# A change to a kernel

A Trainium2 kernel in Tile. Each change is traced through the code before it is run; then its result is given, and at the end why.

## The inputs

The reference program's inputs, by name, type and shape:

~~~text
L0_attn_u: float32 [2, 1024, 128]
L0_attn_W_in: float32 [772, 128]
L0_attn_conv_w: float32 [512, 4]
L0_attn_conv_b: float32 [512]
L0_attn_dt_bias: float32 [4]
L0_attn_A_log: float32 [4]
L0_attn_D: float32 [4]
L0_attn_norm_weight: float32 [256]
L0_attn_W_out: float32 [128, 256]
L0_ffn_w1: float32 [8, 128, 64]
L0_ffn_b1: float32 [8, 64]
L0_ffn_w2: float32 [8, 64, 128]
L0_ffn_b2: float32 [8, 128]
L0_ffn_centroids: float32 [8, 128]
L0_ffn_w_route: float32 [8, 128]
L1_attn_Wq: float32 [128, 128]
L1_attn_Wk: float32 [128, 128]
L1_attn_Wv: float32 [128, 128]
L1_attn_Wb: float32 [128]
L1_attn_ln_g: float32 [128]
L1_attn_ln_b: float32 [128]
L1_ffn_router_w: float32 [8, 128]
L1_ffn_experts_bias: float32 [8]
L1_ffn_w1: float32 [8, 128, 256]
L1_ffn_w3: float32 [8, 128, 256]
L1_ffn_w2: float32 [8, 256, 128]
L1_ffn_sw1: float32 [1, 128, 256]
L1_ffn_sw3: float32 [1, 128, 256]
L1_ffn_sw2: float32 [1, 256, 128]
L2_attn_ln_g: float32 [128]
L2_attn_ln_b: float32 [128]
L2_attn_w_qkv: float32 [128, 384]
L2_attn_b_qkv: float32 [384]
L2_attn_w_gate: float32 [128, 128]
L2_attn_b_gate: float32 [128]
L2_attn_w_proj: float32 [128, 128]
L2_attn_b_proj: float32 [128]
L2_ffn_norm1_w: float32 [128]
L2_ffn_Wq: float32 [128, 128]
L2_ffn_Wk: float32 [128, 32]
L2_ffn_Wv: float32 [128, 32]
L2_ffn_Wo: float32 [128, 128]
L2_ffn_norm2_w: float32 [128]
L2_ffn_router_w: float32 [128, 8]
L2_ffn_router_b: float32 [8]
L2_ffn_W1: float32 [8, 128, 512]
L2_ffn_b1: float32 [8, 512]
L2_ffn_W2: float32 [8, 128, 512]
L2_ffn_b2: float32 [8, 512]
L2_ffn_W3: float32 [8, 512, 128]
L2_ffn_b3: float32 [8, 128]
L3_attn_norm_w: float32 [128]
L3_attn_op_w: float32 [128, 128]
L3_attn_op_b: float32 [128]
L3_attn_f_in_w: float32 [514, 64]
L3_attn_f_conv_w: float32 [384, 4]
L3_attn_f_conv_b: float32 [384]
L3_attn_f_dt_bias: float32 [2]
L3_attn_f_A_log: float32 [2]
L3_attn_f_D: float32 [2]
L3_attn_f_gnorm_w: float32 [128]
L3_attn_f_outp_w: float32 [64, 128]
L3_attn_b_in_w: float32 [514, 64]
L3_attn_b_conv_w: float32 [384, 4]
L3_attn_b_conv_b: float32 [384]
L3_attn_b_dt_bias: float32 [2]
L3_attn_b_A_log: float32 [2]
L3_attn_b_D: float32 [2]
L3_attn_b_gnorm_w: float32 [128]
L3_attn_b_outp_w: float32 [64, 128]
L3_ffn_router_w: float32 [16, 128]
L3_ffn_router_bias: float32 [16]
L3_ffn_up_proj: float32 [16, 128, 64]
L3_ffn_gate_proj: float32 [16, 128, 64]
L3_ffn_down_proj: float32 [16, 64, 128]
L3_ffn_sh_gate: float32 [128, 128]
L3_ffn_sh_up: float32 [128, 128]
L3_ffn_sh_down: float32 [128, 128]
~~~

## The kernel

This version passes the check below. Parts that the changes do not touch are left out, as marked.

~~~python
from contextlib import ExitStack
import numpy as np
import concourse.bacc as bacc
import concourse.bass as bass
import concourse.tile as tile
from concourse import mybir
from concourse.bass_utils import run_bass_kernel_spmd
F32 = mybir.dt.float32
F32R = mybir.dt.float32r
I32 = mybir.dt.int32
AF = mybir.ActivationFunctionType
ALU = mybir.AluOpType
AX = mybir.AxisListType
PSUM = bass.MemoryType.PSUM
DRAM = bass.MemoryType.DRAM
P = 128
NB, SEQ = 2, 1024
T = NB * SEQ
NT = T // P
TPB = SEQ // P
G = 4
NG = NT // G
LATE = [b * NG // NB + n for n in range(NG // NB) for b in range(NB)]
BIG = 1e30
def blocks_of(rows, E):
    return (2 * T + E * (rows - 1)) // rows
MOST = max(r // P * blocks_of(r, E) for r, E in ((P, 8), (2 * P, 8), (P, 16)))
class Pack:
    def __init__(self):
        self.parts, self.at, self.n = [], {}, 0
    def add(self, name, a):
        a = np.asarray(a)
        rows, dims = a.shape[0], a.shape[1:]
        flat = np.zeros((P, int(np.prod(dims))), np.float32)
        flat[:rows] = a.reshape(rows, -1)
        self.at[name] = (rows, self.n, dims)
# ... lines 37 to 40 left out
class View:
    def __init__(self, t, pack):
        self.t, self.at = t, pack.at
    def __getitem__(self, name):
        rows, off, dims = self.at[name]
        n = int(np.prod(dims))
        ap = self.t[:rows, off : off + n]
# ... lines 48 to 126 left out
def pack_l2(i):
# ... lines 128 to 136 left out
    half = P // 2
    theta = f(1.0) / f(10000.0) ** (np.arange(half, dtype=f) / f(half))
    ang = np.arange(SEQ, dtype=f)[:, None] * theta[None, :].astype(f)
    ang = ang.astype(f).reshape(TPB, P, half).transpose(1, 0, 2)
# ... lines 141 to 173 left out
def pack_l3(i):
# ... lines 175 to 182 left out
    for d in "fb":
        k.add(d + "cb", per_channel(i[f"L3_attn_{d}_conv_b"], 3))
        for n in ("dt_bias", "A_log"):
            k.add(d + n, rows_to_all(i[f"L3_attn_{d}_{n}"]))
# ... lines 187 to 211 left out
class Kern:
    def __init__(self, tc, c):
        self.tc, self.nc, self.c = tc, tc.nc, c
        self.turn = 0
    def copy(self, out, in_):
        self.turn += 1
        if self.turn % 2:
            self.nc.scalar.copy(out, in_)
        else:
            self.nc.vector.tensor_copy(out, in_)
    def mm(self, out, lhsT, rhs, start=True, stop=True):
        self.nc.tensor.matmul(out, lhsT=lhsT, rhs=rhs, start=start, stop=stop)
    def to_feature_major(self, ps, src, dst, g):
        pt = ps.tile([P, G, P], F32, name="tp", tag="ps")
        for j in range(G):
            self.nc.tensor.transpose(pt[:, j, :], src(g * G + j), self.c["ident"])
        self.copy(dst[:, g * G * P : (g + 1) * G * P], pt.rearrange("p a b -> p (a b)"))
    def rsqrt(self, out, in_, mul, eps):
        nc = self.nc
# ... lines 231 to 237 stand in the diff
        for j in range(n):
# ... lines 239 to 252 stand in the diff
        if xs is not None:
            keep_rows(self, xs, xn, g)
        self.to_feature_major(ps, lambda i: xn[:, i, :], self.xT, g)
        self.mean_squares(self.ms[:, g * G : (g + 1) * G], mv, rs)
    def sumsq(self, pool, out, in_):
        junk = pool.tile([P, in_.free_size()], F32, name="junk", tag="junk", bufs=2)
        self.nc.scalar.activation(junk, in_, AF.Square, accum_out=out)
    def softplus(self, pool, out, x, shape):
        nc = self.nc
        t = lambda n: pool.tile(shape, F32, name="sp" + n, tag="sp" + n)
        e, s, s2, q = t("e"), t("s"), t("s2"), t("q")
        nc.vector.scalar_tensor_tensor(e, x, -1.0, x, ALU.mult, ALU.min)
        nc.scalar.activation(e, e, AF.Exp)
        nc.vector.tensor_scalar_add(s, e, 2.0)
        nc.vector.reciprocal(s, s)
        nc.vector.tensor_mul(s, s, e)
        nc.vector.tensor_mul(s2, s, s)
        nc.vector.tensor_scalar_mul(q, s2, 1.0 / 17.0)
        for k in (15, 13, 11, 9, 7, 5, 3):
            nc.vector.scalar_tensor_tensor(q, q, 1.0 / k, s2, ALU.add, ALU.mult)
        nc.vector.scalar_tensor_tensor(q, q, 1.0, s, ALU.add, ALU.mult)
        nc.vector.tensor_scalar_max(out, x, 0.0)
        nc.vector.scalar_tensor_tensor(out, q, 2.0, out, ALU.mult, ALU.add)
    def top2(self, pool, lg, E):
# ... lines 277 to 280 left out
        for n in range(2):
# ... lines 282 to 289 left out
            if n == 0:
                rest = pool.tile(big, F32, name="rrest", tag="rrest")
                nc.vector.scalar_tensor_tensor(rest, hot, -3e38, cur, ALU.mult, ALU.add)
# ... lines 293 to 304 left out
    def logits(self, pool, ps, xT, w, bias, E):
        pl = ps.tile([P, NT, E], F32, name="plg", tag="ps")
        for i in range(NT):
            self.mm(pl[:, i, :], xT[:, i * P : (i + 1) * P], w)
# ... lines 309 to 311 left out
    def add_scaled(self, acc, i, out, w):
        self.nc.vector.scalar_tensor_tensor(acc[:, i, :], out, w, acc[:, i, :], ALU.mult, ALU.add)
class StateSpace:
    def __init__(self, K, pool, ps, parts):
        self.K, self.pool, self.ps, self.parts = K, pool, ps, parts
        for k, m in enumerate(parts):
            m["state"], m["halo"], m["front"], m["key"] = {}, {}, {}, k
    def steps(self, dt):
        K, pool, ps, parts = self.K, self.pool, self.ps, self.parts
# ... lines 321 to 334 left out
        for k, m in enumerate(parts):
            na = tile(f"na{k}", [P, H])
            nc.scalar.activation(na, m["A_log"], AF.Exp)
            nc.vector.scalar_tensor_tensor(dA[:, k], dt[:, k], -1.0, na.unsqueeze(1).to_broadcast([P, NT, H]), ALU.mult, ALU.mult)
# ... lines 339 to 343 left out
    def stacked(self, units):
        K, ps = self.K, self.ps
        nc = K.nc
        W = G * P
        made = []
        for m, b, n in units:
            nx = m["H"] // 2
            tile = lambda name, shape, bufs=2: self.pool.tile(shape, F32, name="u" + name, tag="u" + name, bufs=bufs)
            xs, sz = tile("xs", [P, nx + 2, W]), tile("sz", [P, nx, W])
# ... lines 353 to 355 left out
            made.append((m, xs, sz, [X[:, b, l0 + near : l0 + near + W], X[:, b, l0 + far : l0 + far + W]]))
            m["front"][b, n] = xs, sz
        for k in range(nx + 2):
            for m, xs, sz, cols in made:
# ... lines 360 to 362 left out
                nc.scalar.activation(xs[:, k, :], px, AF.Silu, bias=m["cb"][:, k : k + 1])
        for k in range(nx):
            banks = []
            for m, xs, sz, cols in made:
# ... lines 367 to 369 left out
            for (m, xs, sz, cols), pz in zip(made, banks):
                nc.scalar.activation(sz[:, k, :], pz, AF.Silu)
    def front(self, units, busy=False):
        nc, K, ps = self.K.nc, self.K, self.ps
        pool = nc.vector if busy else nc.gpsimd
        W = G * P
        tl = lambda a, j: a[:, j * P : (j + 1) * P]
        made = []
        for m, b, n in units:
            nx = m["H"] // 2
            tile = lambda name, shape, bufs=2: self.pool.tile(shape, F32, name="u" + name, tag="u" + name, bufs=bufs)
            xr, xs, sz = tile("xr", [P, nx + 2, W + 3]), tile("xs", [P, nx + 2, W]), tile("sz", [P, nx, W])
# ... lines 382 to 386 left out
            made.append((m, xr, xs, sz, slice(self.start(m, b, n) * P, (self.start(m, b, n) + G) * P)))
            m["front"][b, n] = xs, sz
        for k in range(nx + 2):
            banks = []
            for m, xr, xs, sz, cols in made:
                banks.append(ps.tile([P, W], F32, name="px", tag="ps"))
                K.mm(banks[-1], tl(m["wx"], k), m["xT"][:, cols])
            for (m, xr, xs, sz, cols), px in zip(made, banks):
                base = 0 if m["back"] else 3
                nc.scalar.activation(xs[:, k, :], px, AF.Identity, bias=m["cb"][:, k : k + 1], scale=m["cw"][:, k, 3:4])
                K.copy(xr[:, k, base : base + W], px)
                for t in range(3):
                    at = 3 - t if m["back"] else t
                    nc.vector.scalar_tensor_tensor(xs[:, k, :], xr[:, k, at : at + W], m["cw"][:, k, t : t + 1], xs[:, k, :], ALU.mult, ALU.add)
                nc.scalar.activation(xs[:, k, :], xs[:, k, :], AF.Silu)
        for (m, b, n), (_, xr, _, _, _) in zip(units, made):
# ... lines 403 to 406 left out
        for k in range(nx):
            banks = []
            for m, xr, xs, sz, cols in made:
                banks.append(ps.tile([P, W], F32, name="pz", tag="ps"))
                K.mm(banks[-1], tl(m["wz"], k), m["xT"][:, cols])
            for (m, xr, xs, sz, cols), pz in zip(made, banks):
# ... lines 413 to 416 left out
    def unit(self, m, b, n, busy=False):
        K, ps = self.K, self.ps
# ... lines 419 to 423 left out
        xs, sz = m["front"].pop((b, n))
        four = [P, G, P]
        W = G * P
        tile = lambda name, shape, bufs=2: self.pool.tile(shape, F32, name="u" + name, tag="u" + name, bufs=bufs)
        bank = lambda name, shape=[P, W]: ps.tile(shape, F32, name=name, tag="ps")
# ... lines 429 to 449 left out
        for k in range(nx + 1):
            pt = bank("pt", four)
            for j in range(G):
                nc.tensor.transpose(pt[:, j, :], tl(xs[:, k, :], j), c["ident"])
# ... lines 454 to 459 left out
        for j in range(G):
            K.mm(pcb[:, j, :], tl(xs[:, nx, :], j), tl(xs[:, nx + 1, :], j))
# ... lines 462 to 469 left out
        for a, j in enumerate(order):
# ... lines 471 to 476 left out
            for k in range(nx):
# ... lines 478 to 480 left out
                for h in range(2):
                    half = slice(64 * h, 64 * h + 64)
                    nc.vector.scalar_tensor_tensor(new[:, k, half], state[:, k, half], m["dec"][:, i0 + j, 2 * k + h : 2 * k + h + 1], pst[:, k, half], ALU.mult, ALU.add)
# ... lines 484 to 488 left out
        for k in range(nx):
            py = bank("py")
            for j in range(G):
                for h in range(2):
                    half = slice(64 * h, 64 * h + 64)
                    K.mm(py[half, j * P : (j + 1) * P], xdt[:, k, j, half], E[:, j, 2 * k + h, :])
            nc.vector.scalar_tensor_tensor(y[:, k, :], xs[:, k, :], m["D"][:, k : k + 1], py, ALU.mult, ALU.add)
            live = [(j, st) for j, st in states if st is not None]
            pi = bank("pi")
            for j, st in live:
                K.mm(tl(pi, j), st[:, k, :], tl(xs[:, nx + 1, :], j))
            at = slice(min(j for j, _ in live) * P, (max(j for j, _ in live) + 1) * P)
            t = tile("t", [P, W])
            nc.vector.tensor_mul(t[:, at], pi[:, at], eA[:, k, at])
            pool.tensor_add(y[:, k, at], y[:, k, at], t[:, at])
            pool.tensor_mul(y[:, k, :], y[:, k, :], sz[:, k, :])
            nc.scalar.activation(sq[k], y[:, k, :], AF.Square)
        for j in range(G):
            for k in range(nx):
                K.mm(pss[:, j : j + 1], tl(sq[k], j), c["ones"][:, :1], k == 0, k == nx - 1)
        r = tile("r", [P, G])
        K.rsqrt(r, pss, 1.0 / (P * nx), 1e-5)
        po = bank("pyo", four)
        for j in range(G):
            for k in range(nx):
                K.mm(po[:, j, :], tl(y[:, k, :], j), m["wo"][:, k, :], k == 0, k == nx - 1)
        for j in range(G):
# ... lines 516 to 522 stand in the diff
        pf = es.enter_context(tc.tile_pool(name="f0", bufs=1))
        sa = es.enter_context(tc.tile_pool(name="sa0", bufs=5, space=PSUM))
        sf = es.enter_context(tc.tile_pool(name="sf0", bufs=3, space=PSUM))
        for g in range(NG):
            K.norm(g, sf)
        cs = pf.tile([8, 1], F32, name="cs")
        cn = pf.tile([8, P], F32, name="cn")
        nc.scalar.activation(cn, w["cent"], AF.Square, accum_out=cs)
        nc.scalar.activation(cs, cs, AF.Sqrt)
        nc.vector.tensor_scalar_max(cs, cs, 1e-12)
        nc.vector.reciprocal(cs, cs)
        nc.vector.tensor_scalar_mul(cn, w["cent"], cs)
        pcn = sf.tile([P, 8], F32, name="pcn", tag="ps")
        K.mm(pcn, cn, c["ident"][:8, :8])
        wr = pf.tile([P, 20], F32, name="wr")
        nc.vector.tensor_copy(wr[:, :8], pcn)
        nc.vector.tensor_copy(wr[:, 8:16], w["wr"])
        nc.vector.tensor_copy(wr[:, 16:], w["wdt"])
        pl = sf.tile([P, NT, 20], F32, name="pl", tag="ps")
        for i in range(NT):
            K.mm(pl[:, i, :], xT[:, i * P : (i + 1) * P], wr)
# ... lines 544 to 552 left out
        m = dict(H=4, back=False, xT=xT, wz=w["wz"], wx=w["wx"], cw=w["cw"], cb=w["cb"], dt_bias=w["dt_bias"], A_log=w["A_log"], D=w["D"], wo=wo, out=out)
# ... lines 554 to 558 left out
        nc.vector.tensor_scalar_mul(rn, K.ms, float(P))
# ... lines 560 to 566 left out
        (m1, _), (m2, _) = K.top2(pf, lg, 8)
# ... lines 568 to 585 left out
        nc.vector.scalar_tensor_tensor(b2, high.bitcast(F32), e["blow"], e["b2"], ALU.mult, ALU.add)
# ... lines 587 to 591 left out
        for g in LATE:
            pt = sf.tile([32, G, P], F32, name="pgt", tag="ps")
            for j in range(G):
                K.mm(pt[:, j, :], gates4[:, g * G + j, :], c["ident"])
            gT, high = (pf.tile([32, G, P], F32R, name=n, bufs=2) for n in ("gT", "gTh"))
            nc.scalar.copy(high, pt)
            nc.vector.scalar_tensor_tensor(gT, high.bitcast(F32), e["glow"], pt, ALU.mult, ALU.add)
            hT = pf.tile([P, 4, 512], F32, name="hT", bufs=2)
            for k in range(4):
                ph = sf.tile([P, 512], F32, name="ph", tag="ps")
                K.mm(ph, e["w1"][:, k * P : (k + 1) * P], xT[:, g * 512 : (g + 1) * 512])
                nc.scalar.activation(hT[:, k, :], ph, AF.Gelu, bias=e["b1"][:, k : k + 1])
                pg = sf.tile([P, 512], F32, name="pg", tag="ps")
                K.mm(pg, spread[:, k * P : (k + 1) * P], gT.rearrange("p a b -> p (a b)"))
                nc.vector.tensor_mul(hT[:, k, :], hT[:, k, :], pg)
            po = sf.tile([P, G, P], F32, name="po", tag="ps")
            for j in range(G):
                for k in range(4):
                    K.mm(po[:, j, :], hT[:, k, j * P : (j + 1) * P], e["w2"][:, k, :], k == 0, False)
                K.mm(po[:, j, :], gT[:, j, :], b2, False, True)
            acc = pf.tile([P, G, P], F32, name="acc", bufs=2)
# ... lines 613 to 619 stand in the diff
    with ExitStack() as es:
        pa = es.enter_context(tc.tile_pool(name="a1", bufs=1))
        pg = es.enter_context(tc.tile_pool(name="g1", bufs=1))
        pf = es.enter_context(tc.tile_pool(name="f1", bufs=1))
        sa = es.enter_context(tc.tile_pool(name="sa1", bufs=4, space=PSUM))
        sf = es.enter_context(tc.tile_pool(name="sf1", bufs=4, space=PSUM))
        with tc.tile_pool(name="r1", bufs=1) as pr:
            (m1, h1), (m2, h2) = K.top2(pr, K.logits(pr, sf, xT, w["wr"], w["br"], 8), 8)
            d = Dispatch(K, pf, pr, sf, h1, h2, 8, P, inp["lists"])
            w12 = K.pair_softmax(pf, m1, m2)
        pe = es.enter_context(tc.tile_pool(name="e1", bufs=1))
        loaded = {}
        def load_rows(n0):
            loaded[n0] = pf.tile([P, 2, P], F32, name="xb", bufs=3)
            for n in range(n0, min(n0 + 2, d.n)):
                d.load(loaded[n0][:, n - n0, :], n)
        def block(n0):
            if n0 == 0:
                load_rows(0)
                load_rows(2)
            if n0 + 4 < d.n:
                load_rows(n0 + 4)
            pair = range(n0, min(n0 + 2, d.n))
            m = len(pair)
            xb = loaded.pop(n0)
            tw = []
            for n in pair:
                tw.append(pf.tile([P, 768], F32, name="tw", bufs=4))
                d.weights(tw[-1], n, inp["rows"])
            pt = sf.tile([P, 2, P], F32, name="pxb", tag="ps")[:, :m, :]
            for r in range(m):
                nc.tensor.transpose(pt[:, r, :], xb[:, r, :], c["ident"])
            xbT = pf.tile([P, 2, P], F32, name="xbT", bufs=2)[:, :m, :]
            K.copy(xbT, pt)
            pgt = sf.tile([P, 2, 2, P], F32, name="pgb", tag="ps")[:, :m]
            put = sf.tile([P, 2, 2, P], F32, name="pub", tag="ps")[:, :m]
            for r in range(m):
                for k in range(2):
                    K.mm(pgt[:, r, k, :], tw[r][:, k * P : (k + 1) * P], xbT[:, r, :])
                    K.mm(put[:, r, k, :], tw[r][:, 256 + k * P : 256 + (k + 1) * P], xbT[:, r, :])
            hb = pf.tile([P, 2, 2, P], F32, name="hb", bufs=2)[:, :m]
            sg = pf.tile([P, 2, 2, P], F32, name="sgb", bufs=2)[:, :m]
            nc.scalar.activation(sg, pgt, AF.Silu)
            nc.vector.tensor_mul(hb, sg, put)
            po = sf.tile([P, 2, P], F32, name="pob", tag="ps")[:, :m, :]
            for r in range(m):
                for k in range(2):
                    K.mm(po[:, r, :], hb[:, r, k, :], tw[r][:, 512 + k * P : 512 + (k + 1) * P], k == 0, k == 1)
            yb = pf.tile([P, 2, P], F32, name="yb", bufs=4)[:, :m, :]
            K.copy(yb, po)
            for r, n in enumerate(pair):
                d.store(yb[:, r, :], n)
# ... lines 672 to 674 left out
        nc.sync.dma_start(t13[:, 0, :], inp["sw1"][0])
        nc.sync.dma_start(t13[:, 1, :], inp["sw3"][0])
        nc.sync.dma_start(t2, inp["sw2"][0].rearrange("(k p) m -> p k m", p=P))
        def shared(g):
            rhs = xT[:, g * 512 : (g + 1) * 512]
            hT = pe.tile([P, 2, 512], F32, name="hT")
            for k in range(2):
                pgt = sf.tile([P, 512], F32, name="pgt", tag="ps")
                put = sf.tile([P, 512], F32, name="put", tag="ps")
# ... lines 684 to 688 left out
            po = sf.tile(four, F32, name="po", tag="ps")
# ... lines 690 to 696 left out
        def delta(g):
# ... lines 698 to 702 left out
            for j in range(G):
                i = g * G + j
                pk = sa.tile([P, 257], F32, name="pk", tag="ps")
                K.mm(pk, xT[:, i * P : (i + 1) * P], w["wkvb"])
# ... lines 707 to 720 left out
            K.mm(pq, w["wq"], xT[:, g * 512 : (g + 1) * 512])
            nc.scalar.mul(flat(grp(qT, g)), pq, float(P) ** -0.5)
            kT, kbT = tmp("kT"), tmp("kbT")
            for src, dst in ((kg, kT), (kb, kbT)):
                pt = sa.tile(four, F32, name="pkt", tag="ps")
                for j in range(G):
                    nc.tensor.transpose(pt[:, j, :], src[:, j, :], c["ident"])
# ... lines 728 to 789 left out
                K.mm(po, AT[:, i, :], u, t == 0, True)
                nc.scalar.copy(o[:, i, :], po)
                if t < TPB - 1:
                    psn = sa.tile([P, P], F32, name="pS", tag="ps")
                    K.mm(psn, kn[:, i, :], u)
                    Sn = pg.tile([P, P], F32, name="S", tag="S", bufs=4)
                    if t == 0:
                        nc.vector.tensor_copy(Sn, psn)
                    else:
                        nc.vector.tensor_add(Sn, S[b], psn)
                    S[b] = Sn
        def close(g):
            mv, rs = K.moments(pg, lambda j: o[:, g * G + j, :], G, 1e-5, "lo")
            for j in range(G):
                i = g * G + j
                nc.vector.tensor_scalar(o[:, i, :], o[:, i, :], mv[:, j, 0:1], rs[:, j : j + 1], ALU.subtract, ALU.mult)
            nc.gpsimd.tensor_mul(grp(o, g), grp(o, g), w["g"].unsqueeze(1).to_broadcast(four))
# ... lines 807 to 821 stand in the diff
            scan(t)
        for g in LATE[NB:]:
            close(g)
        for g in range(NG):
            shared(g)
# ... lines 827 to 832 stand in the diff
def layer2(K, x, xn, xT, w, inp):
    nc, tc, c = K.nc, K.tc, K.c
    four = [P, G, P]
    flat = lambda a: a.rearrange("p a b -> p (a b)")
    with ExitStack() as es:
        keep = es.enter_context(tc.tile_pool(name="k2", bufs=1))
        s = keep.tile([P, NT, P], F32, name="s")
        h = keep.tile([P, NT, P], F32, name="h")
        with ExitStack() as e1:
            pf = e1.enter_context(tc.tile_pool(name="f2", bufs=1))
            seqs = [Attention(K, pf, xn, w, h, b) for b in range(NB)]
            ms = K.ms
            with tc.tile_pool(name="sn2", bufs=8, space=PSUM) as sn, tc.tile_pool(name="p2", bufs=1) as pp:
                n1 = w["n1"].rearrange("p (f two) -> p f two", two=2)
                turn = {}
                for n, a in (("cos", 0), ("sin", 0), ("cos", 1), ("sin", 1)):
                    turn[n, a] = pp.tile([P, TPB, 64], F32, name=f"{n}{a}")
                    nc.gpsimd.tensor_mul(turn[n, a], w[n], n1[:, :, a].unsqueeze(1).to_broadcast([P, TPB, 64]))
                for a in seqs:
                    a.prepare(pp, sn, ms, turn)
            pl = e1.enter_context(tc.tile_pool(name="l2", bufs=1))
            for a in seqs:
                a.loop = pl
            with tc.manual_schedule(engines={mybir.EngineType.PE}):
                with ExitStack() as e3:
                    sm = e3.enter_context(tc.tile_pool(name="sm2", bufs=3, space=PSUM))
                    sc = e3.enter_context(tc.tile_pool(name="sc2", bufs=2, space=PSUM))
                    so = e3.enter_context(tc.tile_pool(name="so2", bufs=1, space=PSUM))
                    softmax_attention(K, pf, sm, sc, so, seqs)
        with ExitStack() as e2:
            pa = e2.enter_context(tc.tile_pool(name="a2", bufs=1))
            pf = e2.enter_context(tc.tile_pool(name="m2", bufs=1))
            sa = e2.enter_context(tc.tile_pool(name="sa2", bufs=3, space=PSUM))
            sf = e2.enter_context(tc.tile_pool(name="sf2", bufs=5, space=PSUM))
            hT = pf.tile([P, T], F32, name="hnT")
            rs = pf.tile([P, NT], F32, name="rs")
            hn = pf.tile([P, NT, P], F32, name="hn")
            for g in range(NG):
                for i in range(g * G, g * G + G):
                    K.sumsq(pf, rs[:, i : i + 1], h[:, i, :])
                K.rsqrt(rs[:, g * G : (g + 1) * G], rs[:, g * G : (g + 1) * G], 1.0 / P, 1e-6)
                for i in range(g * G, g * G + G):
                    nc.vector.scalar_tensor_tensor(hn[:, i, :], h[:, i, :], rs[:, i : i + 1], w["n2"], ALU.mult, ALU.mult)
                keep_rows(K, inp["lists"][0], hn, g)
                K.to_feature_major(sf, lambda i: hn[:, i, :], hT, g)
            with tc.tile_pool(name="r2", bufs=1) as pr:
                (m1, h1), (m2, h2) = K.top2(pr, K.logits(pr, sf, hT, w["wr"], w["br"], 8), 8)
# ... lines 880 to 887 stand in the diff
                loaded[n] = pf.tile([P, 2, P], F32, name="xb", bufs=3)
                for r in range(2):
                    d.load(loaded[n][:, r, :], 2 * n + r)
            for n in range(d.n):
                for m in range(0 if n == 0 else n + 2, min(n + 3, d.n)):
                    load_rows(m)
                for _ in range(turns.count(n)):
                    next(linear)
                t = pf.tile([P, inp["rows"].shape[2]], F32, name="tw", bufs=3)
                d.weights(t, n, inp["rows"])
                xb = loaded.pop(n)
                pt = sf.tile([P, 2, P], F32, name="pxb", tag="ps")
                for r in range(2):
                    nc.tensor.transpose(pt[:, r, :], xb[:, r, :], c["ident"])
                xbT = pf.tile([P, 2 * P], F32, name="xbT", bufs=2)
                K.copy(xbT, flat(pt))
                hh = pe.tile([P, 4, 2 * P], F32, name="hh", bufs=2)
                for k0 in (0, 2):
                    p1 = sf.tile([P, 2, 2 * P], F32, name="p1", tag="ps")
                    p2 = sf.tile([P, 2, 2 * P], F32, name="p2", tag="ps")
                    for k in (k0, k0 + 1):
                        K.mm(p1[:, k - k0, :], t[:, k * P : (k + 1) * P], xbT)
                        K.mm(p2[:, k - k0, :], t[:, 512 + k * P : 512 + (k + 1) * P], xbT)
                        sg = pf.tile([P, 2 * P], F32, name="sg", bufs=2)
                        nc.scalar.activation(sg, p1[:, k - k0, :], AF.Silu, bias=t[:, 1536 + k : 1537 + k])
                        nc.vector.scalar_tensor_tensor(hh[:, k, :], p2[:, k - k0, :], t[:, 1540 + k : 1541 + k], sg, ALU.add, ALU.mult)
                po = sf.tile([P, 2, P], F32, name="po", tag="ps")
                for r in range(2):
                    for k in range(4):
                        K.mm(po[:, r, :], hh[:, k, r * P : (r + 1) * P], t[:, 1024 + k * P : 1024 + (k + 1) * P], k == 0, k == 3)
                yb = pf.tile([P, 2, P], F32, name="yb", bufs=3)
# ... lines 919 to 924 stand in the diff
                nc.vector.tensor_mul(grp(h, g), grp(h, g), grp(s, g))
                nc.vector.tensor_add(grp(x, g), grp(x, g), grp(h, g))
                K.norm(g, sf, inp["lists"][0])
class Dispatch:
    def __init__(self, K, keep, pool, ps, h1, h2, E, R, lists):
        self.K, self.n, self.R, self.E = K, blocks_of(R, E), R, E
        self.xs, self.ys = lists
        self.out = []
        nc, tc, c = K.nc, K.tc, K.c
        big = [P, NT, E]
        flat = lambda a: a.rearrange("p a b -> p (a b)")
        tile = lambda n, shape, dt=F32: pool.tile(shape, dt, name="d" + n, tag="d" + n)
        lt, ones, both = tile("lt", [P, P], F32R), tile("on", [P, P], F32R), tile("bo", big, F32R)
        nc.vector.tensor_copy(lt, c["lt"])
        nc.vector.tensor_copy(ones, c["ones"])
        nc.vector.tensor_add(both, h1, h2)
# ... lines 941 to 969 left out
        nc.vector.scalar_tensor_tensor(place, first.unsqueeze(1).to_broadcast(big), float(R), place, ALU.mult, ALU.add)
# ... lines 971 to 975 left out
        whole = tile("wh", [P, 2 * NT], I32)
        nc.vector.tensor_copy(whole, flat(at))
        digits = []
        for n, (op, by) in (("hi", (ALU.logical_shift_right, 7)), ("lo", (ALU.bitwise_and, P - 1))):
            part, as_f = tile(n + "i", [P, 2 * NT], I32), tile(n, [P, 2 * NT])
# ... lines 981 to 983 left out
        rows = self.n * (R // P)
        wide = rows + rows % 2
# ... lines 986 to 997 left out
        self.to, self.of_token = (keep.tile([P, wide], I32, name=n) for n in ("dto", "dfrom"))
        nc.vector.tensor_scalar_add(self.to, pi, float(2 * T))
# ... lines 1000 to 1005 left out
        self.of = keep.tile([P, self.n], I32, name="dof")
        nc.vector.tensor_scalar_min(self.of, ex, float(E - 1))
    def load(self, dst, n):
        self.K.nc.gpsimd.indirect_dma_start(dst, None, self.xs, bass.IndirectOffsetOnAxis(self.of_token[:, n : n + 1], 0))
    def weights(self, dst, n, rows):
        nc = self.K.nc
        e = nc.values_load(self.of[0:1, n : n + 1], engines=[mybir.EngineType.SP], min_val=0, max_val=self.E - 1, skip_runtime_bounds_check_because="a count of experts, at most E - 1")
        nc.sync.dma_start(dst, rows[bass.ds(e, 1)].rearrange("e p m -> p (e m)"))
    def store(self, src, n):
        d = self.K.nc.gpsimd.indirect_dma_start(self.ys, bass.IndirectOffsetOnAxis(self.to[:, n : n + 1], 0), src, None, bounds_check=2 * T - 1, oob_is_err=False)
# ... lines 1016 to 1018 left out
    def fetch(self, pool, acc, g, weights):
        nc, tc = self.K.nc, self.K.tc
        slots = self.ys.rearrange("(k i p) d -> p k i d", k=2, p=P)
        for k, wk in enumerate(weights):
            y = pool.tile([P, G, P], F32, name="yt", tag="yt", bufs=4)
            d = nc.sync.dma_start(y, slots[:, k, g * G : (g + 1) * G, :])
            for q in self.out:
                tc.add_manual_dep(d.ins, q.ins.name, mybir.DependencyInfo(mybir.DependencyClass.Sync, mybir.DependencyReason.DATA), reason="slots of any block")
# ... lines 1027 to 1029 left out
def keep_rows(K, xs, src, g):
    K.nc.sync.dma_start(xs.rearrange("(i p) d -> p i d", p=P)[:, g * G : (g + 1) * G, :], grp(src, g))
def linear_attention(K, pa, sa, xT, ms, w, s):
# ... lines 1033 to 1037 left out
    K.rsqrt(r2, ms, 1.0, 1e-5)
# ... lines 1039 to 1044 left out
    for g in range(NG):
# ... lines 1046 to 1049 left out
        for j in range(G):
            i = g * G + j
            pq = sa.tile([P, 512], F32, name="pqg", tag="ps")
            K.mm(pq, xT[:, i * P : (i + 1) * P], wq)
            nc.vector.tensor_add(qg[:, j, 384:], pq[:, 384:], bq[:, 384:])
            nc.vector.scalar_tensor_tensor(qg[:, j, :384], pq[:, :384], r2[:, i : i + 1], bq[:, :384], ALU.mult, ALU.add)
            nc.scalar.activation(sig[:, j, :], qg[:, j, 384:], AF.Sigmoid, accum_out=gsum[:, j : j + 1])
        kvs.memset(qg[:, :, 384:400], 1.0)
        nc.vector.tensor_scalar(gsum, gsum, 1.0 / P, 1e-5, ALU.mult, ALU.add)
        nc.vector.reciprocal(gsum, gsum)
        qk, e = two("qk", [P, G, 256], 2), two("e", [P, G, 256])
        for j in range(G):
            nc.vector.scalar_tensor_tensor(qk[:, j, :].rearrange("p (a b) -> p a b", b=P), qg[:, j, :256].rearrange("p (a b) -> p a b", b=P), gsum[:, j : j + 1], sig[:, j, :].unsqueeze(1).to_broadcast([P, 2, P]), ALU.mult, ALU.mult)
# ... lines 1063 to 1113 left out
            K.mm(pp[:, j, :], aT[:, j, :], w["wp"])
        nc.vector.tensor_add(grp(s, g), pp, w["bp"].unsqueeze(1).to_broadcast(four))
        yield
class Attention:
    def __init__(self, K, pf, xn, w, h, b):
        self.K, self.pf, self.xn, self.w, self.h, self.b = K, pf, xn, w, h, b
        self.mT, self.ao = {}, {}
    def parts(self, pp, dst, src, low):
        high = pp.tile([P, 512], F32R, name="high", tag="high", bufs=2)
        self.K.nc.scalar.copy(high, src)
        self.K.nc.vector.scalar_tensor_tensor(dst, high.bitcast(F32), low, src, ALU.mult, ALU.add)
    def prepare(self, pp, sc, ms, turn):
        K, pf, xn, w, b = self.K, self.pf, self.xn, self.w, self.b
        nc, c = K.nc, K.c
        four = [P, G, P]
        xrT = pp.tile([P, SEQ], F32, name="xrT", bufs=2)
        rs = pp.tile([P, TPB], F32, name="ars", bufs=2)
# ... lines 1131 to 1137 stand in the diff
            pair = xw.rearrange("p t (f two) -> p t f two", two=2)
            xe, xo = pair[:, :, :, 0], pair[:, :, :, 1]
            at = slice(g * G, g * G + G)
            cose, sine, coso, sino = (turn[n, a][:, at, :] for a in range(2) for n in ("cos", "sin"))
            xr = pp.tile(four, F32, name="xr", bufs=2)
            t2 = pp.tile([P, G, 64], F32, name="t2", bufs=2)
            t3 = pp.tile([P, G, 64], F32, name="t3", bufs=2)
            nc.gpsimd.tensor_mul(xr[:, :, :64], xe, cose)
            nc.gpsimd.tensor_mul(t2, xo, sino)
            nc.gpsimd.tensor_sub(xr[:, :, :64], xr[:, :, :64], t2)
            nc.gpsimd.tensor_mul(xr[:, :, 64:], xe, sine)
            nc.gpsimd.tensor_mul(t3, xo, coso)
            nc.gpsimd.tensor_add(xr[:, :, 64:], xr[:, :, 64:], t3)
            K.to_feature_major(sc, lambda i: xr[:, i % G, :], xrT, g)
        self.qT = qT = pf.tile([P, 4, SEQ], F32R, name="qT", bufs=2)
        self.kT = kT = pf.tile([P, SEQ], F32R, name="kT", bufs=2)
        self.va = va = pf.tile([P, TPB, 4, 32], F32, name="va", bufs=2)
# ... lines 1155 to 1177 left out
    def maxima(self, sb, shared, sm):
        K, pf, qT, kT = self.K, self.pf, self.qT, self.kT
# ... lines 1180 to 1184 left out
        starts = sorted({a for a, *_ in banks})
        mx = pf.tile([P, len(starts), 4, 4], F32, name=f"mx{len(starts)}", bufs=3)
        def bank(a, m, j, k, g, masked):
# ... lines 1188 to 1191 left out
            def scores():
                if not masked:
                    tile.append(sm.tile([P, 512], F32, name="pm", tag="pm"))
                rows = slice(32 * g, 32 * g + 32)
                for jj in range(k):
                    K.mm(tile[0][:, jj * m : (jj + 1) * m], qT[rows, j + jj, now], kT[rows, a : a + m], not masked, jj == k - 1 or not masked)
# ... lines 1198 to 1200 left out
        def largest():
# ... lines 1202 to 1209 left out
            nc.vector.scalar_tensor_tensor(m[:, :, :, 1], top, -1.0, m[:, :, :, 0].bitcast(F32), ALU.mult, ALU.subtract)
# ... lines 1211 to 1217 left out
    def weights(self, sb, tb, shared, sc):
        K, qT, kT = self.K, self.qT, self.kT
        scale = float(np.float32(1.0) / np.sqrt(np.float32(8.0)))
        now = slice(sb * P, (sb + 1) * P)
        pair = [P, 2, 4, P]
        psc = [sc.tile(pair, F32, name="psc", tag="ps") for _ in range(2)]
        bank = lambda g: psc[g // 2][:, g % 2]
        rows = lambda g: slice(32 * g, 32 * g + 32)
# ... lines 1226 to 1229 left out
        for g in range(4):
            K.mm(bank(g), kT[rows(g), tb * P : (tb + 1) * P], qT[rows(g), :, now], tb < sb, False)
        for g in range(4):
            K.mm(bank(g), shared["ones"][rows(g), :], self.mT[sb][rows(g), :, :], False, True)
        self.pr = []
        for ps in psc:
            pr = self.loop.tile(pair, F32, name="pr", bufs=4)
# ... lines 1237 to 1246 left out
    def close(self, sb, sm):
        K, pf, w = self.K, self.pf, self.w
# ... lines 1249 to 1264 left out
        def third():
            ph = sm.tile([P, P], F32, name="pho", tag="pm")
            K.mm(ph, aT, w["wo"])
            nc.vector.tensor_add(self.h[:, i, :], ph, self.xn[:, i, :])
        return first, second, third
def softmax_attention(K, pf, sm, sc, so, seqs):
# ... lines 1271 to 1280 left out
    tiles = [(b, sb) for b in range(NB) for sb in range(TPB)]
    steps = [(b, sb, tb) for b, sb in tiles for tb in range(sb + 1)]
    first = [steps.index((b, sb, 0)) for b, sb in tiles]
    plan = []
    for n, (b, sb) in enumerate(tiles):
# ... lines 1286 to 1288 left out
    def take(kind, s, most):
# ... lines 1290 to 1295 left out
        while len(out) < min(want, most):
            p = next(p for p in plan if p[kind])
# ... lines 1298 to 1310 left out
    def whole(units):
        for full, _ in units:
            if full:
                full()
    def rows(units):
        live = [r() for _, r in units]
        while live:
            live = [r for r in live if next(r, r) is not r]
# ... lines 1319 to 1326 left out
    def phase(units):
        for a in range(0, len(units), 3):
            whole(units[a : a + 3])
            rows(units[a : a + 3])
# ... lines 1331 to 1336 left out
    for s, (b, sb, tb) in enumerate(steps):
        A = seqs[b]
        before = take("masked", s, 3)
        after = take("plain", s, 6)
# ... lines 1341 to 1343 left out
        after = after[:3]
# ... lines 1345 to 1348 left out
        next(w)
        rows(before)
        next(w, None)
        rows(after[:3])
        rows(after[3:])
# ... lines 1354 to 1364 left out
class Weights3:
    def __init__(self, K, pool, ps, w, w3):
        nc = K.nc
        self.x = []
        for dr in "fb":
            wst = w3[dr + "cw"]
            nc.gpsimd.tensor_mul(wst, wst, w3[dr + "wx"].unsqueeze(1).to_broadcast([P, 2, 384]))
            nc.vector.tensor_scalar_mul(wst, wst, w3[dr + "n"])
            self.x.append(wst)
        self.z = pool.tile([P, P], F32, name="wzn")
        nc.vector.tensor_scalar_mul(self.z, w["wz"], w["nw"])
        self.r = pool.tile([P, 20], F32, name="wrn")
        nc.vector.tensor_copy(self.r[:, :16], w["wr"])
        nc.vector.tensor_scalar_mul(self.r[:, 16:], w["wdt"], w["nw"])
        self.o = []
        for n, dr in enumerate("fb"):
            rows = slice(64 * n, 64 * n + 64)
            pw = ps.tile([P, P], F32, name="pwo", tag="ps")
            K.mm(pw, w["outp"][rows, :], w["opT"][rows, :])
            self.o.append(pool.tile([P, 1, P], F32, name=dr + "wo"))
            nc.vector.tensor_scalar_mul(self.o[n][:, 0, :], pw, w[dr + "nw"])
def layer3(K, x, xn, xT, w, inp, out):
    nc, tc, c = K.nc, K.tc, K.c
    four = [P, G, P]
    with ExitStack() as es:
        pa = es.enter_context(tc.tile_pool(name="a3", bufs=1))
        pf = es.enter_context(tc.tile_pool(name="f3", bufs=1))
        sa = es.enter_context(tc.tile_pool(name="sa3", bufs=4, space=PSUM))
        sf = es.enter_context(tc.tile_pool(name="sf3", bufs=4, space=PSUM))
        made = inp["made"]()
        X = [pa.tile([P, NB, SEQ + 2], F32, name=f"X{d}") for d in "fb"]
        nc.gpsimd.memset(X[0][:, :, :3], 0.0)
        nc.gpsimd.memset(X[1][:, :, SEQ - 1 :], 0.0)
        rs = pa.tile([P, NT], F32, name="ars")
        pl = sf.tile([P, NT, 20], F32, name="plg", tag="ps")
        t3 = tc.tile_pool(name="t3", bufs=1)
# ... lines 1401 to 1407 stand in the diff
                nc.scalar.activation(xw[:, j, :P], xn[:, i, :], AF.Copy, scale=rs[:, i : i + 1])
            nc.gpsimd.tensor_copy(xw[:, :, P:], xw[:, :, :64])
            b, l0 = g * G // TPB, g * G % TPB * P
            for swap in range(2):
                pt = sa.tile(four, F32, name="tpx", tag="ps")
                for j in range(G):
                    nc.tensor.transpose(pt[:, j, :], xw[:, j, 64 * swap : 64 * swap + P], c["ident"])
                pt = pt.rearrange("p a b -> p (a b)")
                up, down = pt[:64], pt[64:]
                if swap:
                    m = min(512, SEQ - 1 - l0)
                    K.copy(X[0][64:, b, l0 + 3 : l0 + 3 + m], down[:, :m])
                    m = 0 if l0 else 1
                    K.copy(X[1][:64, b, l0 + m - 1 : l0 + 511], up[:, m:])
                else:
                    K.copy(X[0][:64, b, l0 + 2 : l0 + 514], up)
                    K.copy(X[1][64:, b, l0 : l0 + 512], down)
            for i in range(g * G, g * G + G):
                K.mm(pl[:, i, :], xT[:, i * P : (i + 1) * P], made.r)
        t3.__exit__(None, None, None)
        with tc.tile_pool(name="r3", bufs=1) as pr:
# ... lines 1429 to 1431 left out
            nc.vector.tensor_mul(pdt, pl[:, :, 16:], rs.unsqueeze(2).to_broadcast([P, NT, 4]))
            (m1, h1), (m2, h2) = K.top2(pr, lg, 16)
            d = Dispatch(K, pf, pr, sf, h1, h2, 16, P, inp["lists"])
            w12 = K.pair_softmax(pf, m1, m2)
        pe = es.enter_context(tc.tile_pool(name="e3", bufs=1))
        s0 = pa.tile([P, NT, P], F32, name="s")
        for g in range(NG):
            nc.gpsimd.tensor_add(grp(s0, g), grp(xn, g), w["opb"].unsqueeze(1).to_broadcast(four))
        def gated(i, po, r):
            nc.vector.scalar_tensor_tensor(s0[:, i, :], po, r, s0[:, i, :], ALU.mult, ALU.add)
        parts = []
        for n, dr in enumerate("fb"):
            parts.append(dict(H=2, back=n == 1, X=X[n], wz=made.z, wx=made.x[n], cb=w[dr + "cb"], dt_bias=w[dr + "dt_bias"], A_log=w[dr + "A_log"], D=w[dr + "D"], wo=made.o[n], out=gated))
# ... lines 1445 to 1451 left out
        def load_rows(n0):
            loaded[n0] = pf.tile(four, F32, name="xb", bufs=2)
            for n in range(n0, min(n0 + 4, d.n)):
                d.load(loaded[n0][:, n - n0, :], n)
        load_rows(0)
        for n0 in range(0, d.n, 4):
            part = range(n0, min(n0 + 4, d.n))
            m = len(part)
            if n0 + 4 < d.n:
                load_rows(n0 + 4)
            xb = loaded.pop(n0)
            tw = pf.tile([P, 4, 256], F32, name="tw", bufs=3)
            for n in part:
                d.weights(tw[:, n - n0, :], n, inp["rows"])
            pt = sf.tile(four, F32, name="pxb", tag="ps")[:, :m, :]
# ... lines 1467 to 1470 left out
            pg = sf.tile(four, F32, name="pgb", tag="ps")[:, :m, :]
# ... lines 1472 to 1477 left out
            pt = sf.tile([64, 4, P], F32, name="phb", tag="ps")[:, :m, :]
# ... lines 1479 to 1482 left out
            po = sf.tile(four, F32, name="pob", tag="ps")[:, :m, :]
# ... lines 1484 to 1490 left out
        for g in range(NG):
            rhs = xT[:, g * 512 : (g + 1) * 512]
            pgt = sf.tile([P, 512], F32, name="pgt", tag="ps")
            put = sf.tile([P, 512], F32, name="put", tag="ps")
# ... lines 1495 to 1500 left out
            po = sf.tile(four, F32, name="psh", tag="ps")
# ... lines 1502 to 1514 left out
def build(tc, io, packs):
    nc = tc.nc
    with ExitStack() as ctx:
        pool = ctx.enter_context(tc.tile_pool(name="const", bufs=1))
        x = pool.tile([P, NT, P], F32, name="x")
        src = io["x"].rearrange("b (t p) d -> p (b t) d", p=P)
        for g in range(NG):
            nc.sync.dma_start(grp(x, g), src[:, g * G : (g + 1) * G, :])
        xn = pool.tile([P, NT, P], F32, name="xn")
        xT = pool.tile([P, T], F32, name="xT")
        def load(into, n, by=nc.scalar):
            t = into.tile([P, packs[n].n], F32, name="w_" + n)
            by.dma_start(t, io[n])
            return View(t, packs[n])
        K = Kern(tc, load(pool, "c"))
        K.x, K.xn, K.xT, K.small = x, xn, xT, pool
        K.ms = pool.tile([P, NT], F32, name="ms")
        dram = ctx.enter_context(tc.tile_pool(name="lists", bufs=1, space=DRAM))
        lists = {n: dram.tile([rows, P], F32, name=n) for n, rows in (("xs", T), ("ys", 2 * T))}
        views = {}
# ... lines 1535 to 1552 stand in the diff
    packs = {"c": const_pack(), "l0": pack_l0(i), "e0": pack_e0(i), "l1": pack_l1(i), "l2": pack_l2(i), "l3": pack_l3(i), "x3": pack_x3(i)}
    arrays = {n: k.array() for n, k in packs.items()}
    arrays.update(rows1=rows_l1(i), rows2=rows_l2(i), rows3=rows_l3(i))
    arrays["x"] = np.ascontiguousarray(i["L0_attn_u"])
    for n in ("sw1", "sw3", "sw2"):
        arrays[n] = np.ascontiguousarray(i["L1_ffn_" + n])
    nc = bacc.Bacc("TRN2", target_bir_lowering=False, num_devices=1)
    io = {n: nc.dram_tensor(f"in_{n}", a.shape, F32, kind="ExternalInput").ap() for n, a in arrays.items()}
    io["out"] = nc.dram_tensor("out", (NB, SEQ, P), F32, kind="ExternalOutput").ap()
    with tile.TileContext(nc) as tc:
        build(tc, io, packs)
    r = run_bass_kernel_spmd(nc, [{f"in_{n}": a for n, a in arrays.items()}], core_ids=[0])
    return r.results[0]["out"]
~~~

## The check

Each version is built for the chip and then run in the instruction-level simulator with its race detector on. The run must end, and the outputs must be finite and agree with the reference within bounds. A version can fail by a data race, a semaphore race, a deadlock, NaN or inf, wrong values, a read of memory that it has not written, or a refusal by the build. The simulator fills memory that was never written with NaN and refuses most reads of bytes that still belong to an earlier tile. Tile gives a tile its slot at its first write; tiles of one tag take their slots in the order in which the code first writes them, while other ready work may be reordered; a deadlock over slots is found when the kernel is built. The race detector takes semaphore waits and drains, with what follows from them, as order. Queue order serves between TensorE's matmuls and transposes, except in the row-tile case below; on another engine it does not order a compute instruction's write after an earlier compute instruction's read, whatever the distance. It also counts as data races, when nothing orders them, two engines on one PSUM bank and 32-partition quadrant, reads included; two matmuls from different row tiles of one tiling mode into one bank and quadrant; and two Pool instructions in which different Q7 cores both read or both write the same 16 partitions, the cores being counted from each operand's start partition. A wait on an engine's compute instruction covers its earlier compute instructions. Most reads of SBUF or PSUM bytes last written under another tensor's name are refused, padding included.

## Change 1, to the kernel above

~~~diff
--- before.py
+++ after.py
@@ -231,7 +231,21 @@
         nc.vector.tensor_scalar(out, in_, mul, eps, ALU.mult, ALU.add)
         nc.scalar.activation(out, out, AF.Sqrt)
         nc.vector.reciprocal(out, out)
-    def moments(self, pool, src, n, eps, tag):
+    def rsqrt_pool(self, out, in_, eps):
+        p = self.nc.gpsimd
+        n = in_.free_size()
+        tile = lambda name: self.small.tile([P, n], F32, name=name, tag=f"{name}{n}", bufs=2)
+        v, h, t = tile("rqv"), tile("rqh"), tile("rqt")
+        p.tensor_scalar_add(v, in_, eps)
+        p.tensor_copy(h, v.bitcast(I32))
+        p.tensor_scalar(h, h, -0.5, float(0x5F3759DF), ALU.mult, ALU.add)
+        p.tensor_copy(out.bitcast(I32), h)
+        for _ in range(3):
+            p.tensor_mul(t, out, out)
+            p.tensor_mul(t, t, v)
+            p.tensor_scalar(t, t, -0.5, 1.5, ALU.mult, ALU.add)
+            p.tensor_mul(out, out, t)
+    def moments(self, pool, src, n, eps, tag, quiet=False):
         nc = self.nc
         mv = pool.tile([P, n, 2], F32, name=tag + "mv", tag=tag + "mv", bufs=2)
         rs = pool.tile([P, n], F32, name=tag + "rs", tag=tag + "rs", bufs=2)
@@ -239,14 +253,17 @@
             st = pool.tile([P, 6], F32, name=tag + "st", tag=tag + "st", bufs=4)
             nc.vector.bn_stats(st, src(j))
             nc.vector.bn_aggr(mv[:, j, :], st)
-        self.rsqrt(rs, mv[:, :, 1], 1.0, eps)
+        if quiet:
+            self.rsqrt_pool(rs, mv[:, :, 1], eps)
+        else:
+            self.rsqrt(rs, mv[:, :, 1], 1.0, eps)
         return mv, rs
     def mean_squares(self, out, mv, rs):
-        self.nc.vector.tensor_mul(out, mv[:, :, 1], rs)
-        self.nc.vector.tensor_mul(out, out, rs)
+        self.nc.gpsimd.tensor_mul(out, mv[:, :, 1], rs)
+        self.nc.gpsimd.tensor_mul(out, out, rs)
     def norm(self, g, ps, xs=None):
         x, xn = self.x, self.xn
-        mv, rs = self.moments(self.small, lambda j: x[:, g * G + j, :], G, 1e-5, "ln")
+        mv, rs = self.moments(self.small, lambda j: x[:, g * G + j, :], G, 1e-5, "ln", quiet=True)
         for j in range(G):
             i = g * G + j
             self.nc.vector.tensor_scalar(xn[:, i, :], x[:, i, :], mv[:, j, 0:1], rs[:, j : j + 1], ALU.subtract, ALU.mult)
@@ -516,7 +533,7 @@
             m["out"](i0 + j, po[:, j, :], r[:, j : j + 1])
 def grp(a, g):
     return a[:, g * G : (g + 1) * G, :]
-def layer0(K, x, xn, xT, w, e, xs):
+def layer0(K, x, xn, xT, w, e):
     nc, tc, c = K.nc, K.tc, K.c
     with ExitStack() as es:
         pa = es.enter_context(tc.tile_pool(name="a0", bufs=1))
@@ -613,7 +630,6 @@
             nc.scalar.activation(acc, po, AF.Silu)
             nc.vector.tensor_mul(grp(s, g), grp(s, g), acc)
             nc.vector.tensor_add(grp(x, g), grp(x, g), grp(s, g))
-            K.norm(g, sf, xs)
 def layer1(K, x, xn, xT, w, inp):
     nc, tc, c = K.nc, K.tc, K.c
     four = [P, G, P]
@@ -807,15 +823,12 @@
             nc.gpsimd.tensor_add(grp(o, g), grp(o, g), w["b"].unsqueeze(1).to_broadcast(four))
         for g in LATE[:NB]:
             delta(g)
-        half = 20
-        for n0 in range(0, half, 2):
+        for n0 in range(0, d.n, 2):
             block(n0)
         for t in range(G):
             scan(t)
         for g in LATE[NB:]:
             delta(g)
-        for n0 in range(half, d.n, 2):
-            block(n0)
         for g in LATE[:NB]:
             close(g)
         for t in range(G, TPB):
@@ -827,6 +840,7 @@
         for g in LATE:
             d.fetch(pe, acc, g, w12)
             nc.scalar.activation(grp(acc, g), grp(acc, g), AF.Silu)
+        for g in LATE:
             nc.vector.tensor_mul(grp(acc, g), grp(acc, g), grp(o, g))
             nc.vector.tensor_add(grp(x, g), grp(x, g), grp(acc, g))
             K.norm(g, sf)
@@ -880,8 +894,8 @@
                 d = Dispatch(K, pf, pr, sf, h1, h2, 8, 2 * P, inp["lists"])
                 w12 = K.pair_softmax(pf, m1, m2)
             pe = e2.enter_context(tc.tile_pool(name="e2", bufs=1))
+            inp["load"]()
             linear = linear_attention(K, pa, sa, xT, ms, w, s)
-            inp["next"](sf)
             turns = [0, 0, d.n // 2, d.n - 1]
             loaded = {}
             def load_rows(n):
@@ -919,6 +933,7 @@
                 nc.vector.tensor_add(yb, po, t[:, 1544:].unsqueeze(1).to_broadcast([P, 2, P]))
                 for r in range(2):
                     d.store(yb[:, r, :], 2 * n + r)
+            inp["next"](sf)
             for g in range(NG):
                 d.fetch(pe, h, g, w12)
                 nc.scalar.activation(grp(h, g), grp(h, g), AF.Silu)
@@ -1131,7 +1146,7 @@
         for g in range(TPB // G):
             tiles = range(b * TPB + g * G, b * TPB + g * G + G)
             gr = rs[:, g * G : (g + 1) * G]
-            K.rsqrt(gr, ms[:, tiles.start : tiles.stop], 1.0, 1e-6)
+            K.rsqrt_pool(gr, ms[:, tiles.start : tiles.stop], 1e-6)
             xw = pp.tile(four, F32, name="xw", bufs=2)
             for j, i in enumerate(tiles):
                 nc.scalar.activation(xw[:, j, :], xn[:, i, :], AF.Copy, scale=gr[:, j : j + 1])
@@ -1401,7 +1416,7 @@
         tmp = t3.__enter__()
         for g in range(NG):
             gr = rs[:, g * G : (g + 1) * G]
-            K.rsqrt(gr, K.ms[:, g * G : (g + 1) * G], 1.0, 1e-5)
+            K.rsqrt_pool(gr, K.ms[:, g * G : (g + 1) * G], 1e-5)
             xw = tmp.tile([P, G, 192], F32, name="xw", bufs=2)
             for j in range(G):
                 i = g * G + j
@@ -1535,18 +1550,20 @@
         with tc.tile_pool(name="const0", bufs=1) as pool0:
             w0 = load(pool0, "l0")
             e0 = load(pool0, "e0")
-            layer0(K, x, xn, xT, w0, e0, lists["xs"])
+            layer0(K, x, xn, xT, w0, e0)
         later = ctx.enter_context(tc.tile_pool(name="const3", bufs=1))
         views["l3"] = load(later, "l3")
         pair = lists["xs"], lists["ys"]
         made = {}
-        def ahead(ps):
-            p3 = ctx.enter_context(tc.tile_pool(name="x3", bufs=1, side="right"))
-            made[3] = Weights3(K, p3, ps, views["l3"], load(p3, "x3", nc.sync))
+        def load3():
+            made["pool"] = ctx.enter_context(tc.tile_pool(name="x3", bufs=1, side="right"))
+            made["x3"] = load(made["pool"], "x3", nc.sync)
+        def make3(ps):
+            made[3] = Weights3(K, made["pool"], ps, views["l3"], made["x3"])
         with tc.tile_pool(name="const2", bufs=1) as pool0:
             views.update((n, load(pool0, n)) for n in ("l1", "l2"))
             layer1(K, x, xn, xT, views["l1"], {"rows": io["rows1"], "lists": pair, **{n: io[n] for n in ("sw1", "sw3", "sw2")}})
-            layer2(K, x, xn, xT, views["l2"], {"rows": io["rows2"], "lists": pair, "next": ahead})
+            layer2(K, x, xn, xT, views["l2"], {"rows": io["rows2"], "lists": pair, "load": load3, "next": make3})
         layer3(K, x, xn, xT, views["l3"], {"made": lambda: made[3], "rows": io["rows3"], "lists": pair}, io["out"].rearrange("b (t p) d -> p (b t) d", p=P))
 def kernel(**inputs):
     i = {n: np.asarray(a) for n, a in inputs.items()}
~~~

### Trace

1. Hunks in order.
- `rsqrt_pool` is new: pool `small`, tags `rqv4`, `rqh4`, `rqt4`, bufs 2, all on Pool.
- `moments` gains `quiet`.
- `mean_squares` moves from Vector to Pool.
- `norm` passes `quiet=True`.
- `layer0` loses its `xs` argument, and the end of its last loop loses `K.norm(g, sf, xs)`.
- `layer1` runs all `block` calls before `scan`, and its last loop is split in two.
- `layer2` calls `inp["load"]()` where the weights step was, and `inp["next"](sf)` after the block loop.
- `prepare` and `layer3` use `rsqrt_pool`.
- `build` drops the `xs` argument and splits `ahead` into `load3` and `make3`.

2. `rsqrt_pool`, shapes and legality. `in_` is `mv[:, :, 1]`, [128, 4], or four columns of `ms`, so `n` = 4 at each call. All operands are SBUF, which Pool can access. `tensor_copy(h, v.bitcast(I32))` converts the integer bit pattern to a float. For v = 1 the bits are 1065353216, and h = 1597463007 - 532676608, about 1.0648e9. That is below 2^31, so the write to `out.bitcast(I32)` does not overflow. Fp32 rounding near 1e9 moves the integer by at most about 64 units, a relative change near 1e-5 in the guess. The guess is good to a few percent, and three Newton steps take 3e-2 to roughly 1e-3, 3e-6 and then fp32 rounding. Values agree with the old square root and reciprocal. New space is 3 tags x 2 slots x 16 bytes before padding, which is small.

3. Does the Pool chain race between Q7 cores? Every operand starts at partition 0 and spans 128, so core k reads and writes 16k..16k+15 in each instruction. The Trainium skill's GPSIMD page warns about an instruction that reads partitions a different core wrote. Here the same core wrote them, and Tile also puts semaphores on the tracked dependencies. `v`, `h` and `t` are each written before they are read. `out` is first written as int32 through a bitcast of the same tile, then read as F32, under one name.

4. `mean_squares` on Pool reads `mv` and `rs` and writes `K.ms`. All are SBUF tiles that Tile tracks, with no PSUM operand. `prepare` and `layer3` read `K.ms` as `in_` and write `rs`, a different tile, so no Newton step disturbs its own input.

5. The removed call in `layer0`. For each g in `LATE` the old call did four things: it wrote `xn[:, group]` from the updated `x`, wrote `xT` through `to_feature_major`, wrote `K.ms`, and, since `xs is not None`, ran `keep_rows(self, xs, xn, g)`. That last is the DMA from `xn` into `lists["xs"]`. Is the work done elsewhere before layer 1 needs it?

6. After `nc.vector.tensor_add(grp(x, g), grp(x, g), grp(s, g))` comes `def layer1`. Its text from `with ExitStack() as es:` through `store` in `block` is printed without a gap. It opens the pools and goes directly to `K.top2(pr, K.logits(pr, sf, xT, w["wr"], ...))`. No `K.norm` stands before it. In `build`, between `layer0(K, x, xn, xT, w0, e0)` and `layer1(...)` there are only `later`, `views["l3"]`, `pair`, `made`, two function definitions and the loads of `l1` and `l2`. No normalisation there either.

7. What `xT` holds then. `layer0` starts with `for g in range(NG): K.norm(g, sf)` on the kernel's input. So `logits` and `delta` in layer 1 read the norm of the input instead of the norm of layer 0's result. The bytes are written and finite, and the wrong values are certain.

8. What `lists["xs"]` holds. It is created by `dram.tile([rows, P], F32, name=n)` in pool `lists`, which allocates and writes nothing. Printed writers of it are `keep_rows` calls. One stands in `layer2` before its `Dispatch`. One is reached through `K.norm(g, sf, inp["lists"][0])` at the end of `layer2`. The third was the removed one. The early `K.norm(g, sf)` of layer 0 passes no `xs`, and the one at the end of layer 1 passes none and comes after the blocks. So the first writer in code order is now in layer 2.

9. Who reads it first? `Dispatch(K, pf, pr, sf, h1, h2, 8, P, inp["lists"])` sets `self.xs`. `block(0)` calls `load_rows(0)`, which calls `d.load(loaded[0][:, 0, :], 0)`: an `indirect_dma_start` that gathers 128 rows from `self.xs`. For `d.n` = (4096 + 8*127)//128 = 39 blocks, every gather (n = 0, 19, 38 alike) reads rows that nothing has written. Could the left-out lines of `Dispatch.__init__` fill `xs`? The diff does not touch them, and the constructor is given `h1`, `h2` and counts rather than rows. The passing code filled `xs` outside it in both layer 0 and layer 2, so the printed lines leave no writer for layer 1.

10. The consequence. The gather reads memory never written, whether the simulator refuses the read, Tile finds a tile read with no first write, or NaN travels on through `pxb`, `hb`, `yb` and `ys` into `acc`. The read comes before any output comparison.

11. Remaining places. Layer 1 block order: `range(0, 39, 2)` runs 0..38, and `load_rows(n0 + 4)` stops at n0 = 34 with 38 as the last, so each `loaded.pop` has its entry. Pool `sf` tiles keep their order of use.

12. The split last loop of layer 1: each `d.fetch` for g writes its own group of `acc` through `yt` slots that `fetch` itself consumes. The second loop reads them through tracked dependencies.

13. Layer 2: `load3` opens `x3` at the right side, at the same nesting point as before, since `linear_attention` is a generator and its body starts only at the first `next`. `make3` reads `made["x3"]`, loaded earlier, and takes its `pwo` banks from `sf`, still open. `made[3]` is set before layer 3 calls `inp["made"]()`.

14. Weighing. The riskiest arithmetic, the integer guess on Pool, closes. Two faults come from the same removed line: stale `xT` (wrong values, seen only in the comparison) and unwritten `xs` (met at layer 1's first gather). The unwritten read is certain on every schedule and is expected to be met first, with NaN as its alternative appearance. The version is expected to fail on a read of never-written memory.

Verdict before the run: it reads memory that it has not written, or goes out of bounds (chance of passing: 3 in 100).

### Result

The version produced NaN or inf.

~~~text
NonfiniteError: xs_70 has 16384 nan elements, 100% of the runs that the gather moves
~~~

## Trying a fix

Steps 8 and 9 hold. The 16384 nan elements in `xs_70` are the 128 x 128 values of one `d.load` gather in layer 1, 100% unwritten. The removed `K.norm(g, sf, xs)` supplied them, and also the new `xn`, `xT` and `K.ms`; `xs`, `xn` and `xT` must return.

~~~diff
--- before.py
+++ after.py
@@ -534,5 +534,5 @@
 def grp(a, g):
     return a[:, g * G : (g + 1) * G, :]
-def layer0(K, x, xn, xT, w, e):
+def layer0(K, x, xn, xT, w, e, xs):
     nc, tc, c = K.nc, K.tc, K.c
     with ExitStack() as es:
@@ -631,4 +631,5 @@
             nc.vector.tensor_mul(grp(s, g), grp(s, g), acc)
             nc.vector.tensor_add(grp(x, g), grp(x, g), grp(s, g))
+            K.norm(g, sf, xs)
 def layer1(K, x, xn, xT, w, inp):
     nc, tc, c = K.nc, K.tc, K.c
@@ -1551,5 +1552,5 @@
             w0 = load(pool0, "l0")
             e0 = load(pool0, "e0")
-            layer0(K, x, xn, xT, w0, e0)
+            layer0(K, x, xn, xT, w0, e0, lists["xs"])
         later = ctx.enter_context(tc.tile_pool(name="const3", bufs=1))
         views["l3"] = load(later, "l3")
~~~

Four calls over `LATE` write all 2048 rows of `xs` and refresh `xn`, `xT` and `K.ms` before layer 1. The call takes one `tp` bank from the same three-slot pool as in the passing kernel and adds no tag. The rest of the change stays, Pool `rsqrt_pool` included. What remains is the risk hidden so far: its rounding may turn a near tie in routing, or the reordered layers may exceed a bound. Chance of passing: 87 in 100.

The patched version passed the check.

The run confirms that restoring the writer closes the fault, and the rest of the change passes with it, `rsqrt_pool` and the reordered blocks included; the patched version was not run on a chip. The patch cures the fault. It gives up one part of the change: `K.norm(g, sf, xs)` is back in the last loop of `layer0`. The try says that `xs`, `xn` and `xT` must return. The printed lines of layer 1 bear that out for `xs` and `xT`, and for `xn` as the source of `xs`. They show no read of `K.ms` before the `K.norm(g, sf)` at the end of `layer1` writes it again. The routing and bound risks in the forecast did not show on this check's inputs.

## Why change 1 failed

A buffer must have a writer before its first reader in the code. The rule comes from the code itself: Tile orders a read after the writes that stand before it in the code, and cannot supply one that is missing. The check's NaN fill only makes the gap visible.

Before the change, `K.norm(g, sf, xs)` in the last loop of `layer0` protected the gathers. A chip would be harmed too: by the code, the gather would fetch whatever HBM held.

The trace in hindsight. Steps 5, 8 and 9 decided it. The result settles step 10's open choice: the read was not refused, and NaN was caught at the gather, so it did not have to travel on to `acc`. Step 14 and the verdict named the right cause but put the wrong form first: the run reports NaN, which step 14 held only as the alternative.

Step 7's second fault, stale `xT`, is real in the failing version. The patched version does not have it, since the restored `K.norm` also runs `to_feature_major`.

Recounted: (4096 + 1016)//128 = 39 blocks, the last prefetch at n0 = 34 loading 38, and 1597463007 - 532676608 = 1064786399. Step 9 rested partly on left-out lines of `Dispatch.__init__`; the message agrees with its reading, and so does the passing run, in which those lines are unchanged.

To carry over. When a change deletes a call with several outputs, list each buffer it wrote, DRAM lists included, and find for each a writer before its next reader. Here one `K.norm` call fed `xn`, `xT`, `K.ms` and, through `keep_rows`, `xs`.
